# A change to a kernel

A Trainium2 kernel in raw Bass. Each change is traced through the code before it is run; then its result is given, and at the end why.

## The inputs

From the reference program:

~~~python
kernel_name = 'mk_decoder_preln_d1_seqx_r8_6a9439'
~~~

The reference program's inputs, by name, type and shape:

~~~text
x: float32 [4, 256, 128]
ctx_1024: float32 [4, 64, 128]
L0_attn_w_qkv: float32 [128, 384]
L0_attn_ln_w: float32 [128]
L0_attn_w_proj: float32 [128, 128]
L0_xattn_ln_gamma: float32 [128]
L0_xattn_ln_beta: float32 [128]
L0_xattn_w_q: float32 [128, 1024]
L0_xattn_w_kv: float32 [128, 2048]
L0_xattn_w_out: float32 [1024, 128]
L0_xattn_b_out: float32 [128]
L0_xattn_gate: float32 [1]
L0_ffn_router_w: float32 [16, 128]
L0_ffn_bias: float32 [16]
L0_ffn_gate_w: float32 [16, 128, 128]
L0_ffn_up_w: float32 [16, 128, 128]
L0_ffn_down_w: float32 [16, 128, 128]
L0_ffn_sh_gate_w: float32 [128, 256]
L0_ffn_sh_up_w: float32 [128, 256]
L0_ffn_sh_down_w: float32 [256, 128]
~~~

## The kernel

This version passes the check below. Parts that the changes do not touch are left out, as marked.

~~~python
from contextlib import ExitStack
import concourse.bass as bass
from concourse import mybir
F32 = mybir.dt.float32
F32R = mybir.dt.float32r
ALU = mybir.AluOpType
ACT = mybir.ActivationFunctionType
AX = mybir.AxisListType
P = 128
QUAD = 32
def decoder_layer(
    nc: bass.Bass,
# ... lines 13 to 33 left out
):
    B, T, D = x_in.shape
    NT = B * T // P
    TPB = T // P
    LS = 32
    HD = 8
# ... lines 40 to 43 left out
    VA = HR * (HD + 1)
    CTX = ctx_in.shape[1]
    INNER = w_q.shape[1]
    DH = 64
    H2 = INNER // DH
    NPAIR = H2 // 2
    E, _, F = gate_w.shape
# ... lines 51 to 55 left out
    CHUNK = 512
    NCH = B * T // CHUNK
    TPC = CHUNK // P
# ... lines 59 to 64 left out
    with ExitStack() as ctx:
        def sb(name, shape, dt=F32):
            return ctx.enter_context(nc.sbuf_tensor(name, shape, dt))
        def sem(name):
            return ctx.enter_context(nc.semaphore(name))
        bank = [ctx.enter_context(nc.psum_tensor(f"bank{i}", [P, 512], F32)) for i in range(4, 8)]
        wide = ctx.enter_context(nc.psum_tensor("wide", [P, 4, 512], F32))
        bank = [wide[:, i, :] for i in range(4)] + [b[:, :] for b in bank]
        wqkv_sb = sb("wqkv_sb", [P, 3 * D])
        wproj_sb = sb("wproj_sb", [P, D])
        wq_sb = sb("wq_sb", [P, INNER])
        wkv_sb = sb("wkv_sb", [P, 2 * INNER])
        wout_sb = sb("wout_sb", [P, NPAIR, D])
# ... lines 78 to 80 left out
        bias_b = sb("bias_b", [P, D])
        rowb = sb("rowb", [P, D + E + 1])
        rw_sb = sb("rw_sb", [E, D])
        rwT = sb("rwT", [P, E])
        ctx_sb = sb("ctx_sb", [P, 2, D])
# ... lines 86 to 88 left out
        dn_shared = sb("dn_shared", [P, NSH, D])
# ... lines 90 to 94 left out
        half = sb("half", [P, 2])
        tgate = sb("tgate", [P, 1])
        x = sb("x", [P, NT, D])
# ... lines 98 to 101 left out
        xn = sb("xn", [P, 3, 2, D])
        xnT = sb("xnT", [P, 2, P])
        sq = sb("sq", [P, 2, D])
# ... lines 105 to 107 left out
        qkn = sb("qkn", [P, 2, 2, D])
# ... lines 109 to 114 left out
        p1T = sb("p1T", [P, NR, P])
        rs1 = sb("rs1", [P, H1])
        yn = sb("yn", [P, H1, HD])
# ... lines 118 to 125 stand in the diff
        s2 = sb("s2", [P, H2, CTX])
        mx2 = sb("mx2", [P, 2, H2])
        p2 = sb("p2", [P, 3, H2, CTX])
        sum2 = sb("sum2", [P, 2, H2])
        rs2 = sb("rs2", [P, 2, H2])
        p2T = sb("p2T", [P, NPAIR, P])
# ... lines 132 to 134 left out
        eneg = sb("eneg", [P, NT, E])
        score = sb("score", [P, NT, E])
        biased = sb("biased", [P, NT, E])
        r_a = sb("r_a", [P, NT, E])
        r_b = sb("r_b", [P, NT, E])
        r_c = sb("r_c", [P, NT, E])
# ... lines 141 to 149 left out
        combine = sb("combine", [P, NT, E])
        zero_col = sb("zero_col", [P, 2])
        keep = sb("keep", [P, NT, E])
        nmean = sb("nmean", [P, 3, NT, 1])
        w_rows_sb = sb("w_rows_sb", [P, NCH, P])
# ... lines 155 to 161 stand in the diff
        aw = [vbd[:, n, :, :, :, :].rearrange("p g r h d -> p (g r h d)")[:, 0:CHUNK] for n in range(3)]
        x_in_s = [sem(f"x_loaded{i}") for i in range(NT)]
# ... lines 164 to 170 left out
        wout_l = sem("wout_loaded")
# ... lines 172 to 174 left out
        rows_st = sem("weight_rows_stored")
        dn_l = sem("dn_loaded")
# ... lines 177 to 184 stand in the diff
        ident_r = sem("ident_ready")
        const_r = sem("const_ready")
# ... lines 187 to 189 left out
        tg_r = sem("tgate_ready")
# ... lines 191 to 203 left out
        qkn_s = sem("qk_normed")
# ... lines 205 to 209 left out
        sm1_s = sem("masked1")
# ... lines 211 to 217 left out
        yn_s = sem("y_normed")
        yTp_s = sem("y_transposed")
        yT_s = sem("yT_copied")
        o1_s = sem("proj_done")
# ... lines 222 to 227 stand in the diff
        sub2_s = sem("sub2")
        p2_s = sem("exp2")
# ... lines 230 to 260 left out
        T1, QK, FOLD, PV = bank[4], bank[5], bank[6], bank[7]
        VCOL, QKTCOL = P, 2 * P
# ... lines 263 to 265 left out
        ONE_PAIR = 4
# ... lines 267 to 270 left out
            same = [n for n in range(k + 1) if routed(n) and (n in BY_VECTOR) == (k in BY_VECTOR)]
            return (awv_s if k in BY_VECTOR else awp_s), len(same)
# ... lines 273 to 279 stand in the diff
            return same[-1] if same else None
        def gu_of(n):
            return gu_shared[:, n, :, :] if n < NSH else gu_routed[:, n - NSH, :, :]
        def dn_of(n):
            return dn_shared[:, n, :] if n < NSH else dn_routed[(n - NSH) * 2 // E][:, (n - NSH) % (E // 2), :]
        T1_TURNS = [("rw", 0), ("xn2", 0), ("xn2", 1), ("xn2", 2), ("xn2", 3), ("xn2", 4), ("x3", 0),
                    ("logits", 0), ("xn2", 5), ("x3", 1), ("logits", 1), ("xn2", 6), ("x3", 2), ("logits", 2),
                    ("xn2", 7), ("x3", 3), ("logits", 3), ("x3", 4), ("logits", 4), ("x3", 5), ("logits", 5),
                    ("x3", 6), ("logits", 6), ("x3", 7), ("logits", 7), ("rows", 0), ("rows", 1)]
        def t1_read(turn):
            kind, t = turn
            return {"xn2": xn2T_s, "x3": x3T_s, "logits": eneg_s, "rw": rwT_s, "rows": rows_s}[kind], t + 1
        def t1_free(kind, t):
# ... lines 293 to 304 stand in the diff
            xt = x_in.rearrange("b (n p) d -> (b n) p d", p=P)
            ot = out.rearrange("b (n p) d -> (b n) p d", p=P)
            def load_x(a, b):
                sp.dma_start(x[:, a:b, :], xt[a:b].rearrange("n p d -> p n d")).then_inc(x_in_s[a], 16)
            def load_spread(k):
                c, e = k // NE, k % NE - NSH
                r = loads_before(k)
                if e == 0:
                    sp.wait_ge(rows_st, 16 * TPC * (c + 1))
                if r < SPREAD:
                    sp.wait_ge(f_copied, unit_no[("kv", NPAIR - 1)] + 1)
                else:
                    used = [n for n in range(k) if routed(n)][r - SPREAD]
                    sp.wait_ge(*weighted(used))
                sp.dma_start(spread[:, r % SPREAD, :, :],
                             w_rows[c, e].partition_broadcast(P)).then_inc(sp_l[r % SPREAD], 16)
            def store_rows(c):
                sp.wait_ge(rows_s, c + 1)
                for t in range(TPC):
                    sp.dma_start(w_rows[c, :, t, :], w_rows_sb[E * t:E * (t + 1), c, :]).then_inc(rows_st, 16)
            def store_half():
                sp.wait_ge(fin_s, 1)
                sp.dma_start(ot[0:TPC].rearrange("n p d -> p n d"), x[:, 0:TPC, :]).then_inc(stored, 16)
            def store_tile(t):
                sp.wait_ge(fin_s, 2 + t - TPC)
                sp.dma_start(ot[t], x[:, t, :]).then_inc(stored, 16)
            load_x(0, 1)
            sp.dma_start(wqkv_sb[:, :], w_qkv).then_inc(wqkv_l, 16)
            load_x(1, 2)
            sp.dma_start(lnw_col[:, :], ln_w.rearrange("(p o) -> p o", o=1)).then_inc(small_l, 16)
            load_x(2, 4)
            sp.dma_start(ctx_sb[:, :, :], ctx_in.rearrange("(n c) s d -> (c s) n d", c=2)).then_inc(ctx_l, 16)
            sp.dma_start(wq_sb[:, :], w_q).then_inc(wq_l, 16)
            load_x(4, NT)
            sp.dma_start(wkv_sb[:, :], w_kv).then_inc(wkv_l, 16)
            sp.dma_start(gamma_col[:, :], gamma.rearrange("(p o) -> p o", o=1)).then_inc(small_l, 16)
            sp.dma_start(beta_col[:, :], beta.rearrange("(p o) -> p o", o=1)).then_inc(small_l, 16)
            sp.dma_start(bias_b[:, :], b_out.partition_broadcast(P)).then_inc(row_l, 16)
            sp.dma_start(rowb[:, D:D + E], router_bias.partition_broadcast(P)).then_inc(rowb_r, 16)
            sp.dma_start(rowb[:, D + E:D + E + 1], gate.partition_broadcast(P)).then_inc(rowb_r, 16)
            sp.dma_start(wproj_sb[:, :], w_proj).then_inc(wproj_l, 16)
            sp.dma_start(wout_sb[:, :, :], w_out.rearrange("(j p) d -> p j d", p=P)).then_inc(wout_l, 16)
            sp.dma_start(rw_sb[:, :], router_w).then_inc(rw_l, 16)
# ... lines 348 to 358 stand in the diff
                sp.dma_start(gu_routed[:, es, 1, :], up_w[es].rearrange("e d f -> d e f")).then_inc(gu_l[1 + g], 16)
            store_rows(0)
# ... lines 361 to 368 left out
            for t in range(TPC, NT, 2):
                store_tile(t)
            sp.wait_ge(stored, 16 * (1 + TPC))
        @block.gpsimd
        def _(pool):
            def norm_scale(n, t, scale, eps):
                pool.wait_ge(mv_s[n], t + 1)
                pool.tensor_scalar(ve[:, n, t, :], mv[:, n, t, 1:2], scale, eps, ALU.mult, ALU.add).then_inc(ve_s[n], 1)
                if n > 0:
                    pool.tensor_scalar(nmean[:, n, t, :], mv[:, n, t, 0:1], -1.0, 0.0,
                                       ALU.mult, ALU.add).then_inc(nm_s[n], 1)
                pool.wait_ge(ve_s[n], t + 1)
                pool.tensor_tensor(rstd[:, n, t, :], ve[:, n, t, :], half[:, 0:1], ALU.pow).then_inc(rstd_s[n], 1)
            def norm_p2(t):
                pool.wait_ge(rs2_s, t + 1)
                pool.tensor_tensor(p2[:, t % 3, :, :], p2[:, t % 3, :, :],
                                   rs2[:, t % 2, :].unsqueeze(2).to_broadcast([P, H2, CTX]), ALU.mult).then_inc(pn2_s, 1)
            def norm_apply(n, t):
# ... lines 387 to 390 left out
                pool.tensor_scalar(xn[:, n, t % 2, :], x[:, t, :], nmean[:, n, t, :], rstd[:, n, t, :],
                                   ALU.add, ALU.mult).then_inc(xn_s[n], 1)
            pool.memset(half[:, :], -0.5).then_inc(zeroed, 1)
# ... lines 394 to 419 left out
            def norm_scale_rest():
                pool.wait_ge(mv_s[0], NT)
                pool.tensor_scalar(ve[:, 0, 3:NT, :], mv[:, 0, 3:NT, 1:2], 1.0, LN_EPS,
                                   ALU.mult, ALU.add).then_inc(ve_s[0], 1)
                pool.wait_ge(ve_s[0], 4)
                pool.tensor_tensor(rstd[:, 0, 3:NT, :], ve[:, 0, 3:NT, :],
                                   half[:, 0:1].unsqueeze(1).to_broadcast([P, NT - 3, 1]),
# ... lines 427 to 442 left out
            def rms(t):
                pool.wait_ge(ss_s, 2 * (t + 1))
# ... lines 445 to 459 stand in the diff
            def split_hi(n):
                pool.wait_ge(gu_l[0 if n < NSH else 1 + (n - NSH) * LOADS // E], 32)
                pool.tensor_tensor(gu_hi[:, n, :, :], gu_of(n),
                                   zero_col[:, :].unsqueeze(2).to_broadcast([P, 2, F]), ALU.add).then_inc(wsplit_hi, 1)
# ... lines 464 to 467 left out
            def weigh(k):
# ... lines 469 to 472 left out
                    pool.wait_ge(y_s, k - 2)
                pool.tensor_tensor(aw[k % 3], act[k % 4],
# ... lines 475 to 504 stand in the diff
            norm_scale(1, 3, 1.0 + LN_EPS, LN_EPS * LN_EPS)
            rms(7)
# ... lines 507 to 581 left out
        def _(sc):
            def gate_tanh():
                sc.wait_ge(rowb_r, 32)
                sc.activation(tgate[:, :], rowb[:, D + E:D + E + 1], ACT.Tanh).then_inc(tg_r, 1)
            def copy_xnT(t):
# ... lines 587 to 589 left out
                sc.copy(xnT[:, t % 2, :], T1[:, 0:P]).then_inc(xnT_s, 1)
            def squares(t):
                sc.wait_ge(qk_s, t + 1)
                for n in range(2):
                    if t >= 1:
                        sc.wait_ge(ss_s, 2 * t)
                    sc.activation(sq[:, n, :], QK[:, n * D:(n + 1) * D], ACT.Square,
                                  accum_out=ss[:, t, n:n + 1]).then_inc(ss_s, 1)
            def scale_qk(t):
# ... lines 599 to 601 left out
                for n in range(2):
                    sc.activation(qkn[:, t % 2, n, :], QK[:, n * D:(n + 1) * D], ACT.Copy,
                                  scale=rqk[:, t, n:n + 1]).then_inc(qkn_s, 1)
            def copy_qkT(t):
# ... lines 606 to 611 left out
                sc.activation(qkT[:, t % 2, :, :].rearrange("p n q -> p (n q)"), T1[:, QKTCOL:QKTCOL + 2 * P], ACT.Copy,
                              scale=lnw_col[:, :]).then_inc(qkT_s, 1)
# ... lines 614 to 619 left out
            def copy_p1T(t):
# ... lines 621 to 623 left out
                sc.copy(p1T[:, :, :].rearrange("p r q -> p (r q)"), PV[:, :]).then_inc(p1Tc_s, 1)
            def copy_yT(t):
# ... lines 626 to 632 stand in the diff
                sc.wait_ge(f_ready, n + 1)
                if kind == "ctx":
                    sc.copy(ctxT[:, :, :].rearrange("p b s -> p (b s)"), FOLD[:, 0:B * CTX]).then_inc(f_copied, 1)
# ... lines 636 to 654 stand in the diff
                    sc.wait_ge(small_l, 48)
                if t >= 2:
                    sc.wait_ge(S2_s, t - 1)
                sc.activation(xn2T[:, t % 2, :], T1[:, 0:P], ACT.Identity, scale=gamma_col[:, :],
                              bias=beta_col[:, :]).then_inc(xn2T_s, 1)
            def exp2(t):
                sc.wait_ge(sub2_s, t + 1)
# ... lines 662 to 665 left out
            def copy_p2T(t, n):
# ... lines 667 to 669 left out
                sc.copy(p2T[:, 4 * n:4 * n + 4, :].rearrange("p j q -> p (j q)"),
                        PT2[n if t < TPC else 1]).then_inc(p2Tc_s, 1)
            def copy_x3T(t):
# ... lines 673 to 676 left out
                sc.copy(x3T[:, t % 2, :], T1[:, P:2 * P]).then_inc(x3T_s, 1)
                sc.wait_ge(x3T_s, t + 1)
                sc.copy(x3hi[:, t * P:(t + 1) * P], x3T[:, t % 2, :]).then_inc(x3hi_s, 1)
            def exp_logits(t):
                sc.wait_ge(lg_s, t + 1)
                sc.activation(eneg[:, t, :], T1[:, 2 * P:2 * P + E], ACT.Exp, scale=-1.0).then_inc(eneg_s, 1)
            def copy_rwT():
                sc.wait_ge(rwT_p, 1)
                sc.copy(rwT[:, :], T1[:, 3 * P:3 * P + E]).then_inc(rwT_s, 1)
            def copy_rows(c):
                sc.wait_ge(rowsT_s, c + 1)
                sc.copy(w_rows_sb[0:TPC * E, c, :], T1[0:TPC * E, 3 * P:4 * P]).then_inc(rows_s, 1)
            def silu(k):
# ... lines 690 to 692 left out
                sc.activation(sil[:, k % 2, :], bank[up_bank(k)], ACT.Silu).then_inc(sil_s, 1)
            def copy_y(c):
# ... lines 695 to 697 left out
                sc.copy(y_sb[:, :], (FOLD, PV)[c]).then_inc(yc_s, 1)
            def store_tile(t):
                sc.wait_ge(fin_s, 2 + t - TPC)
# ... lines 701 to 704 left out
            copy_fold(("ctx", 0))
            copy_qkT(0)
            copy_xnT(1)
            copy_fold(("wq", 0))
            copy_fold(("wq", 1))
            squares(1)
            gate_tanh()
            scale_qk(1)
# ... lines 713 to 719 stand in the diff
            copy_p1T(0)
            copy_fold(("kv", 1))
# ... lines 722 to 728 stand in the diff
            copy_p1T(1)
            copy_fold(("kv", 2))
# ... lines 731 to 737 stand in the diff
            copy_p1T(2)
            copy_fold(("kv", 3))
# ... lines 740 to 746 stand in the diff
            copy_p1T(3)
            copy_fold(("kv", 4))
# ... lines 749 to 755 stand in the diff
            copy_p1T(4)
            copy_fold(("kv", 5))
# ... lines 758 to 764 stand in the diff
            copy_p1T(5)
# ... lines 766 to 794 stand in the diff
            copy_xn2T(4)
            exp2(2)
# ... lines 797 to 877 left out
        def _(dve):
            def norm_stats(n, t):
                if n > 0:
                    dve.wait_ge((res1_s, res2_s)[n - 1], t + 1)
# ... lines 882 to 904 left out
            def mask1(t):
# ... lines 906 to 911 left out
                dve.tensor_tensor(s.rearrange("p (r h) k -> p r h k", r=NR),
                                  wide[:, :, 0:P].rearrange("p r (h k) -> p r h k", h=HR),
                                  causal[:, :].unsqueeze(1).unsqueeze(1).to_broadcast([P, NR, HR, LS]),
                                  ALU.add).then_inc(sm1_s, 1)
            def max1_sub(t):
                s = s1[:, t % 2, :, :]
                dve.wait_ge(sm1_s, t + 1)
# ... lines 919 to 922 left out
            def norm_y(t):
                y = PV[:, 0:NR * VA].rearrange("p (h d) -> p h d", d=HD + 1)
                dve.wait_ge(y1_s, t + 1)
                if t >= 1:
                    dve.wait_ge(yn_s, t)
# ... lines 928 to 930 left out
                    dve.wait_ge(yTp_s, t)
                dve.tensor_tensor(yn[:, :, :], y[:, :, 0:HD], rs1[:, :].unsqueeze(2).to_broadcast([P, H1, HD]),
# ... lines 933 to 939 stand in the diff
                if t >= 2:
                    dve.wait_ge(sub2_s, t - 1)
# ... lines 942 to 945 left out
                dve.tensor_tensor(s2[:, :, :], s, mx2[:, t % 2, :].unsqueeze(2).to_broadcast([P, H2, CTX]),
                                  ALU.subtract).then_inc(sub2_s, 1)
            def softmax2_sum(t):
                dve.wait_ge(p2_s, t + 1)
                dve.tensor_reduce(sum2[:, t % 2, :], p2[:, t % 3, :, :], AX.X, ALU.add).then_inc(sum2_s, 1)
# ... lines 951 to 954 left out
            def residual2(t):
                dve.wait_ge(o2_s, t + 1)
                dve.wait_ge(xn_s[1], t + 1)
                dve.tensor_tensor(x[:, t, :], OUT2[:, 0:D], x[:, t, :], ALU.add).then_inc(res2_s, 1)
# ... lines 959 to 971 left out
            def tiles(c):
                return slice(c * TPC, (c + 1) * TPC), [P, TPC, E], [P, TPC, NGRP, NGRP]
            def biased_scores(c):
# ... lines 975 to 980 left out
                then(dve.tensor_scalar(r_a[:, ts, :], eneg[:, ts, :], 1.0, None, ALU.add))
# ... lines 982 to 1029 left out
            def choose_experts(c):
# ... lines 1031 to 1039 left out
                then(dve.tensor_reduce(need[:, ts], r_b[:, ts, :], AX.X, ALU.add))
                then(dve.tensor_tensor_scan(r_c[:, ts, :].rearrange("p t e -> p (t e)"),
                                            keep[:, ts, :].rearrange("p t e -> p (t e)"),
                                            biased[:, ts, :].rearrange("p t e -> p (t e)"), 0.0, ALU.mult, ALU.add))
            def chosen_scores(c):
                ts, ev, gg = tiles(c)
                all_before()
                then(dve.tensor_tensor(r_c[:, ts, :], r_c[:, ts, :], need[:, ts].unsqueeze(2).to_broadcast(ev),
                                       ALU.add))
# ... lines 1049 to 1052 left out
                then(dve.tensor_tensor(r_b[:, ts, :], r_b[:, ts, :], r_c[:, ts, :], ALU.add))
# ... lines 1054 to 1056 left out
                then(dve.tensor_reduce(wsum[:, ts], r_b[:, ts, :], AX.X, ALU.add))
            def expert_weights(c):
                ts, ev, gg = tiles(c)
                all_before()
                then(dve.tensor_scalar(wsum[:, ts], wsum[:, ts], 1e-20, None, ALU.add))
# ... lines 1062 to 1072 left out
            def head_mask():
                dve.wait_ge(headsel_r, 2)
                dve.tensor_reduce(hmask[:, :], headsel[:, :].rearrange("p (r h) -> p h r", r=NR), AX.X,
# ... lines 1076 to 1084 stand in the diff
                if k >= 4:
                    dve.wait_ge(y_s, k - 3)
                dve.tensor_tensor(act[k % 4], sil[:, k % 2, :], bank[up_bank(k) + 1], ALU.mult).then_inc(g_s, 1)
# ... lines 1088 to 1095 left out
            def add_y():
                dve.wait_ge(yt_s, 1)
                xs = x[:, 0:TPC, :].rearrange("p t d -> p (t d)")
                dve.tensor_tensor(xs, QK, xs, ALU.add).then_inc(fin_s, 1)
            def add_last(m):
                dve.wait_ge(last_s, m + 1)
                dve.tensor_tensor(x[:, TPC + m, :], LAST[m][:, 0:D], x[:, TPC + m, :], ALU.add).then_inc(fin_s, 1)
            norm_stats(0, 0)
            norm_stats(0, 1)
# ... lines 1105 to 1111 stand in the diff
            norm_stats(0, 3)
            norm_stats(0, 4)
            norm_stats(0, 5)
# ... lines 1115 to 1297 left out
        def _(pe):
            def keep_busy(times):
                for _ in range(times):
                    pe.transpose(PV[:, 0:P], ident[:, :], ident[:, :])
            def transpose_xn(n, t, dst):
# ... lines 1303 to 1307 left out
                pe.transpose(dst, xn[:, n, t % 2, :], ident[:, :]).then_inc(xT_s[n], 1)
            def project_qkv(t):
# ... lines 1310 to 1312 left out
                if t >= 1:
                    pe.wait_ge(qkn_s, 2 * t)
                pe.matmul(QK[:, 0:2 * D], xnT[:, t % 2, :], wqkv_sb[:, 0:2 * D],
                          start=True, stop=True).then_inc(qk_s, 1)
            def project_v(t):
# ... lines 1318 to 1320 left out
                wv = wqkv_sb[:, 2 * D:3 * D].rearrange("p (r h d) -> p r h d", r=NR, h=HR)
                for g in range(NG):
                    for h in range(HR):
                        last = pe.matmul(T1[QUAD * h:QUAD * (h + 1), VCOL + QUAD * g:VCOL + QUAD * (g + 1)],
                                         xnT[:, t % 2, LS * g:LS * (g + 1)], wv[:, :, h, :], start=True, stop=True)
                last.then_inc(v_s, 1)
            def transpose_qk(t):
                pe.wait_ge(qkn_s, 2 * (t + 1))
                pe.wait_ge(vbd_s, t + 1)
                for n in range(2):
                    last = pe.transpose(T1[:, QKTCOL + n * P:QKTCOL + (n + 1) * P], qkn[:, t % 2, n, :], ident[:, :])
                last.then_inc(qkTp_s, 1)
            def scores1(t):
                pe.wait_ge(qkT_s, t + 1)
# ... lines 1335 to 1340 stand in the diff
                        last = pe.matmul(wide[QUAD * g:QUAD * (g + 1), r, 0:P],
                                         qkT[rows, t % 2, 0, LS * g:LS * (g + 1)],
                                         kbd[rows, t % 2, g, :, :].rearrange("p h k -> p (h k)"), start=True, stop=True)
                last.then_inc(S1_s, 1)
# ... lines 1345 to 1351 stand in the diff
            def values1(t):
                pe.wait_ge(p1Tc_s, t + 1)
                pe.wait_ge(vbd_s, t + 1)
                for r in range(NR):
                    for g in range(NG):
                        last = pe.matmul(PV[QUAD * g:QUAD * (g + 1), r * VA:(r + 1) * VA],
                                         p1T[:, r, LS * g:LS * (g + 1)],
                                         vbd[:, t % 3, g, r, :, :].rearrange("p h d -> p (h d)"), start=True, stop=True)
# ... lines 1360 to 1379 stand in the diff
                    for m in range(2):
                        last = pe.transpose(FOLD[:, m * P:(m + 1) * P], ctx_sb[:, m, :], ident[:, :])
                elif kind == "wq":
                    pe.wait_ge(wq_l, 16)
# ... lines 1384 to 1417 stand in the diff
                for n in range(2):
                    last = pe.matmul(wide[:, scores_bank(t) + n, :], xn2T[:, t % 2, :], fold_b[:, n * 512:(n + 1) * 512],
                                     start=True, stop=True)
                last.then_inc(S2_s, 1)
# ... lines 1422 to 1429 stand in the diff
                    m = 2 * (4 * n + j)
                    last = pe.transpose(PT2[n if t < TPC else 1][:, j * P:(j + 1) * P],
                                        p2[:, t % 3, m:m + 2, :].rearrange("p h k -> p (h k)"), ident[:, :])
                last.then_inc(p2T_s, 1)
            def output2(t, half_no):
# ... lines 1435 to 1441 left out
                for j in range(half_no * NPAIR // 2, (half_no + 1) * NPAIR // 2):
                    last = pe.matmul(OUT2[:, 0:D], p2T[:, j, :], vo_fold[:, j, b, :],
                                     start=(j == 0), stop=(j == NPAIR - 1))
                if half_no == 1:
                    last.then_inc(o2_s, 1)
            def logits(t):
# ... lines 1448 to 1451 left out
                pe.matmul(T1[:, 2 * P:2 * P + E], x3T[:, t % 2, :], rwT[:, :], start=True, stop=True).then_inc(lg_s, 1)
            def transpose_rw():
                pe.wait_ge(rw_l, 16)
                pe.wait_ge(*t1_free("rw", 0))
                pe.transpose(T1[:, 3 * P:3 * P + E], rw_sb[:, :], ident[0:E, 0:E]).then_inc(rwT_p, 1)
            def transpose_rows(c):
                pe.wait_ge(comb_s, c + 1)
                pe.wait_ge(*t1_free("rows", c))
                pe.transpose(T1[0:TPC * E, 3 * P:4 * P], combine[:, c * TPC:(c + 1) * TPC, :]
                             .rearrange("p t e -> p (t e)"), ident[:, :]).then_inc(rowsT_s, 1)
            def product(m, k):
                c, n = k // NE, k % NE
                lo, hi = gu_lo[:, n, m, :], gu_hi[:, n, m, :]
                cols = slice(c * CHUNK, (c + 1) * CHUNK)
                dst = bank[up_bank(k) + m]
                pe.matmul(dst, lo, x3hi[:, cols], start=True, stop=False)
                pe.matmul(dst, hi, x3lo[:, cols], start=False, stop=False)
                return pe.matmul(dst, hi, x3hi[:, cols], start=False, stop=True)
            def gate(k):
                c, n = k // NE, k % NE
                pe.wait_ge(wsplit_lo, n + 1)
                if n == 0:
                    pe.wait_ge(x3lo_s, TPC * (c + 1))
# ... lines 1475 to 1481 stand in the diff
                pe.wait_ge(wsplit_lo, n + 1)
                if n == 0:
                    pe.wait_ge(x3lo_s, TPC * (c + 1))
# ... lines 1485 to 1491 stand in the diff
                if k == 0:
                    pe.wait_ge(dn_l, 16)
                    pe.wait_ge(p2Tc_s, 2 * TPC - 1)
# ... lines 1495 to 1504 left out
                pe.matmul((FOLD, PV)[c], dn_of(n), rhs, start=(n == 0), stop=(n == NE - 1 or k == NK - 2)).then_inc(y_s, 1)
            def turn_y():
                pe.wait_ge(yc_s, 1)
                pe.wait_ge(res2_s, NT)
                for m in range(TPC):
                    last = pe.transpose(QK[:, m * D:(m + 1) * D], y_sb[:, m * P:(m + 1) * P], ident[:, :])
                last.then_inc(yt_s, 1)
            def turn_last():
# ... lines 1513 to 1516 left out
                for m in range(TPC):
                    pe.matmul(LAST[m][:, 0:D], y_sb[:, m * P:(m + 1) * P], ident[:, :], start=True, stop=False)
            def down_last():
                k = NK - 1
                pe.wait_ge(*weighted(k))
                for m in range(TPC):
                    pe.matmul(LAST[m][:, 0:D], aw[k % 3][:, m * P:(m + 1) * P], dn_of(NE - 1),
# ... lines 1524 to 1529 left out
            fold(("ctx", 0))
            transpose_qk(0)
            fold(("wq", 0), halves=(0,))
            transpose_xn(0, 1, T1[:, 0:P])
            fold(("wq", 0), halves=(1,))
# ... lines 1535 to 1643 stand in the diff
            scores2(3)
            output2(0, 0)
# ... lines 1646 to 1829 left out
~~~

## The check

Each version is built for the chip and then run in the instruction-level simulator with its race detector on. The run must end, and the outputs must be finite and agree with the reference within bounds. A version can fail by a data race, a semaphore race, a deadlock, NaN or inf, wrong values, a read of memory that it has not written, or a refusal by the build. The simulator fills memory that was never written with NaN and refuses most reads of bytes that still belong to an earlier tile.

## Change 1, to the kernel above

~~~diff
--- before.py
+++ after.py
@@ -118,8 +118,7 @@
         yT = sb("yT", [P, P])
         ctxT = sb("ctxT", [P, B, CTX])
         wqT = sb("wqT", [P, NPAIR, D])
-        k2 = sb("k2", [P, 2, B, 2, CTX])
-        v2 = sb("v2", [P, NPAIR, B, 2, CTX])
+        kv = sb("kv", [P, NPAIR, 2, B, CTX])
         qk_fold = sb("qk_fold", [P, B, NPAIR, 2 * CTX])
         vo_fold = sb("vo_fold", [P, NPAIR, B, D])
         xn2T = sb("xn2T", [P, 2, P])
@@ -155,7 +154,7 @@
         y_sb = sb("y_sb", [P, CHUNK])
         w_rows = nc.dram_tensor("w_rows", (NCH, E, TPC, P), F32, kind="Internal").ap()
         spread = wkv_sb[:, :].rearrange("p (s t q) -> p s t q", s=SPREAD, t=TPC)
-        gu_routed = v2[:, :, :, :, :].rearrange("p j b h s -> p (j b h s)").rearrange("p (e m f) -> p e m f", e=E, m=2)
+        gu_routed = kv[:, :, :, :, :].rearrange("p j n b s -> p (j n b s)").rearrange("p (e m f) -> p e m f", e=E, m=2)
         dn_routed = [wq_sb[:, :].rearrange("p (e d) -> p e d", d=D), wqT[:, :, :]]
         sil = kbd[:, :, :, :, :].rearrange("p n g h k -> p n (g h k)")
         act = [s1[:, n, :, :].rearrange("p h k -> p (h k)") for n in range(2)] + [p1[:, n, :] for n in range(2)]
@@ -177,8 +176,6 @@
         stored = sem("stored")
         zeroed = sem("zeroed")
         vbd_zero = sem("vbd_zeroed")
-        k2_zero = sem("k2_zeroed")
-        v2_zero = sem("v2_zeroed")
         late_r = sem("late_constants")
         qmask_r = sem("qmask_ready")
         nm_s = [sem(f"nmean{i}") for i in range(3)]
@@ -222,6 +219,10 @@
         res1_s = sem("residual1")
         f_ready = sem("fold_ready")
         f_copied = sem("fold_copied")
+        a_ready = sem("query_key_fold_ready")
+        a_copied = sem("query_key_fold_copied")
+        vw_ready = sem("value_out_fold_ready")
+        vw_copied = sem("value_out_fold_copied")
         xn2T_s = sem("xn2T_copied")
         S2_s = sem("scores2")
         mx2_s = sem("max2")
@@ -273,7 +274,7 @@
         def loads_before(k):
             return sum(routed(n) for n in range(k))
         def up_bank(k):
-            return 2 if k < ONE_PAIR else 2 * ((k - ONE_PAIR) % 2)
+            return 0 if k < ONE_PAIR else 2 * ((k - ONE_PAIR + 1) % 2)
         LAST = [QK, T1, FOLD, bank[up_bank(NK - 2)]]
         def bank_user(k):
             same = [n for n in range(k) if up_bank(n) == up_bank(k)]
@@ -293,12 +294,21 @@
             n = T1_TURNS.index((kind, t))
             return t1_read(T1_TURNS[n - 1]) if n else (qkT_s, NT)
         def scores_bank(t):
-            return 2 * (t % 2) if t < TPC else 0
-        UNITS = [("ctx", 0), ("wq", 0), ("wq", 1)] + [(kind, j) for j in range(NPAIR - 1) for kind in ("kv", "A")] + \
-            [("kv", NPAIR - 1), ("A", NPAIR - 1)] + [("VW", j) for j in range(NPAIR)]
+            return 2 * ((t + 1) % 2) if t < TPC else 2
+        UNITS = [("ctx", 0), ("wq", 0), ("wq", 1)] + [("kv", j) for j in range(NPAIR)]
         unit_no = {u: n for n, u in enumerate(UNITS)}
-        def fold_bank(u):
-            return QK if u[0] == "VW" and u[1] % 2 == 1 else FOLD
+        VW_BANKS = [(FOLD, QK), (PV, FOLD), (QK, PV), (FOLD, QK)]
+        WIDE_TURNS = [("scores", 0), ("A", 0), ("scores", 1), ("A", 1), ("y", 0), ("out", 0), ("scores", 2),
+                      ("A", 2), ("y", 1), ("out", 1), ("scores", 3), ("A", 3), ("y", 2), ("out", 2), ("scores", 4),
+                      ("A", 4), ("y", 3), ("out", 3), ("scores", 5), ("A", 5), ("y", 4), ("out", 4), ("scores", 6),
+                      ("A", 6), ("y", 5), ("out", 5), ("scores", 7), ("A", 7), ("y", 6), ("out", 6), ("y", 7),
+                      ("out", 7)]
+        def wide_before(turn, kind):
+            return sum(k == kind for k, _ in WIDE_TURNS[:WIDE_TURNS.index(turn)])
+        def fold_slot(h, j):
+            half = qk_fold[:, 0, j, h * CTX:(h + 1) * CTX]
+            pair = 2 * INNER + (CTX if h == 0 else -CTX)
+            return bass.AP(half.tensor, half.offset, [half.ap[0], [pair, 2], [INNER, 2], [1, CTX]])
         block = ctx.enter_context(nc.Block())
         @block.sync
         def _(sp):
@@ -348,11 +358,11 @@
             sp.dma_start(gu_shared[:, :, 0, :], sh_gate_w.rearrange("d (n f) -> d n f", n=NSH)).then_inc(gu_l[0], 16)
             sp.dma_start(gu_shared[:, :, 1, :], sh_up_w.rearrange("d (n f) -> d n f", n=NSH)).then_inc(gu_l[0], 16)
             sp.dma_start(dn_shared[:, :, :], sh_down_w.rearrange("(e f) d -> f e d", f=F)).then_inc(dn_l, 16)
-            sp.wait_ge(f_ready, unit_no[("A", NPAIR - 1)] + 1)
+            sp.wait_ge(a_ready, NPAIR)
             for m in range(2):
                 es = slice(m * E // 2, (m + 1) * E // 2)
                 sp.dma_start(dn_routed[m], down_w[es].rearrange("e f d -> f e d")).then_inc(dn_l, 16)
-            sp.wait_ge(f_ready, len(UNITS))
+            sp.wait_ge(vw_ready, NPAIR // 2)
             for g in range(LOADS):
                 es = slice(g * E // LOADS, (g + 1) * E // LOADS)
                 sp.dma_start(gu_routed[:, es, 0, :], gate_w[es].rearrange("e d f -> d e f")).then_inc(gu_l[1 + g], 16)
@@ -445,15 +455,13 @@
                 pool.tensor_scalar(ms[:, t, :], ss[:, t, :], 1.0 / D, RMS_EPS, ALU.mult, ALU.add).then_inc(ms_s, 1)
                 pool.wait_ge(ms_s, t + 1)
                 pool.tensor_tensor(rqk[:, t, :], ms[:, t, :], half[:, :], ALU.pow).then_inc(rqk_s, 1)
-            def zero_v2(j):
-                pool.memset(v2[:, j, :, :, :], 0.0).then_inc(v2_zero, 1)
             def scale_bias():
                 pool.wait_ge(tg_r, 1)
                 pool.wait_ge(row_l, 16)
                 pool.tensor_scalar(bias_b[:, :], bias_b[:, :], tgate[:, :], None, ALU.mult).then_inc(bo_r, 1)
             def add_bias():
                 pool.wait_ge(bo_r, 1)
-                pool.wait_ge(f_copied, unit_no[("VW", 0)] + 1)
+                pool.wait_ge(vw_copied, 2)
                 head0 = vo_fold[0:CTX, 0, :, :]
                 pool.tensor_tensor(head0, head0, bias_b[0:CTX, :].unsqueeze(1).to_broadcast([CTX, B, D]),
                                    ALU.add).then_inc(bo_r, 1)
@@ -475,30 +483,22 @@
                                    spread[:, r % SPREAD, :, :].rearrange("p t q -> p (t q)"), ALU.mult).then_inc(awp_s, 1)
             rms(0)
             build_kbd(0)
-            zero_v2(0)
-            zero_v2(1)
-            zero_v2(2)
             late_constants()
             rms(1)
             norm_scale(0, 2, 1.0, LN_EPS)
             build_kbd(1)
             norm_scale_rest()
-            zero_v2(3)
             rms(2)
             build_kbd(2)
-            zero_v2(4)
             scale_bias()
             rms(3)
             build_kbd(3)
-            zero_v2(5)
             norm_scale(1, 0, 1.0 + LN_EPS, LN_EPS * LN_EPS)
             rms(4)
             build_kbd(4)
-            zero_v2(6)
             norm_scale(1, 1, 1.0 + LN_EPS, LN_EPS * LN_EPS)
             rms(5)
             build_kbd(5)
-            zero_v2(7)
             norm_scale(1, 2, 1.0 + LN_EPS, LN_EPS * LN_EPS)
             rms(6)
             build_kbd(6)
@@ -626,7 +626,7 @@
                 sc.wait_ge(yTp_s, t + 1)
                 if t >= 1:
                     sc.wait_ge(o1_s, t)
-                sc.copy(yT[:, :], PV[:, 2 * P:3 * P]).then_inc(yT_s, 1)
+                sc.copy(yT[:, :], wide[:, 0, P:2 * P]).then_inc(yT_s, 1)
             def copy_fold(u):
                 kind, j = u
                 n = unit_no[u]
@@ -636,19 +636,18 @@
                 elif kind == "wq":
                     sc.activation(wqT[:, 4 * j:4 * j + 4, :].rearrange("p j d -> p (j d)"), FOLD[:, :], ACT.Copy,
                                   scale=float(DH) ** -0.5).then_inc(f_copied, 1)
-                elif kind == "kv":
-                    sc.wait_ge(v2_zero, j + 1)
-                    for m, dst in enumerate((k2, v2)):
-                        for h in range(2):
-                            hs = slice(DH * h, DH * (h + 1))
-                            last = sc.copy(dst[hs, j % 2 if m == 0 else j, :, h, :],
-                                           FOLD[hs, m * B * CTX:(m + 1) * B * CTX].rearrange("p (b s) -> p b s", b=B))
-                    last.then_inc(f_copied, 1)
-                elif kind == "A":
-                    sc.copy(qk_fold[:, :, j, :], FOLD[:, :].rearrange("p (b s) -> p b s", b=B)).then_inc(f_copied, 1)
                 else:
-                    sc.activation(vo_fold[:, j, :, :].rearrange("p b d -> p (b d)"), fold_bank(u), ACT.Copy,
-                                  scale=tgate[:, :]).then_inc(f_copied, 1)
+                    sc.copy(kv[:, j, :, :, :].rearrange("p n b s -> p (n b s)"), FOLD[:, :]).then_inc(f_copied, 1)
+            def copy_A(j, h):
+                sc.wait_ge(a_ready, j + 1)
+                sc.copy(fold_slot(h, j), wide[:, 2 + h, P:P + B * CTX].rearrange("p (c b s) -> p c b s", c=2, b=2)
+                        ).then_inc(a_copied, 1)
+            def copy_VW(g, n):
+                sc.wait_ge(vw_ready, g + 1)
+                sc.wait_ge(tg_r, 1)
+                sc.activation(vo_fold[:, 2 * g:2 * g + 2, 2 * n:2 * n + 2, :],
+                              VW_BANKS[g][n].rearrange("p (j b d) -> p j b d", j=2, b=2), ACT.Copy,
+                              scale=tgate[:, :]).then_inc(vw_copied, 1)
             def copy_xn2T(t):
                 sc.wait_ge(xT_s[1], t + 1)
                 if t == 0:
@@ -713,7 +712,8 @@
             copy_fold(("kv", 0))
             copy_qkT(1)
             copy_xnT(2)
-            copy_fold(("A", 0))
+            copy_A(0, 0)
+            copy_A(0, 1)
             squares(2)
             exp1(0)
             scale_qk(2)
@@ -722,7 +722,8 @@
             copy_qkT(2)
             copy_xnT(3)
             copy_yT(0)
-            copy_fold(("A", 1))
+            copy_A(1, 0)
+            copy_A(1, 1)
             squares(3)
             exp1(1)
             scale_qk(3)
@@ -731,7 +732,8 @@
             copy_qkT(3)
             copy_xnT(4)
             copy_yT(1)
-            copy_fold(("A", 2))
+            copy_A(2, 0)
+            copy_A(2, 1)
             squares(4)
             exp1(2)
             scale_qk(4)
@@ -740,7 +742,8 @@
             copy_qkT(4)
             copy_xnT(5)
             copy_yT(2)
-            copy_fold(("A", 3))
+            copy_A(3, 0)
+            copy_A(3, 1)
             squares(5)
             exp1(3)
             scale_qk(5)
@@ -749,7 +752,8 @@
             copy_qkT(5)
             copy_xnT(6)
             copy_yT(3)
-            copy_fold(("A", 4))
+            copy_A(4, 0)
+            copy_A(4, 1)
             squares(6)
             exp1(4)
             scale_qk(6)
@@ -758,7 +762,8 @@
             copy_qkT(6)
             copy_xnT(7)
             copy_yT(4)
-            copy_fold(("A", 5))
+            copy_A(5, 0)
+            copy_A(5, 1)
             squares(7)
             exp1(5)
             scale_qk(7)
@@ -766,29 +771,31 @@
             copy_fold(("kv", 6))
             copy_qkT(7)
             copy_yT(5)
-            copy_fold(("A", 6))
+            copy_A(6, 0)
+            copy_A(6, 1)
             exp1(6)
             copy_fold(("kv", 7))
             copy_p1T(6)
             copy_rwT()
             copy_xn2T(0)
-            copy_fold(("A", 7))
+            copy_A(7, 0)
+            copy_A(7, 1)
             copy_yT(6)
             exp1(7)
-            copy_fold(("VW", 0))
             copy_xn2T(1)
             copy_p1T(7)
-            copy_fold(("VW", 1))
             copy_yT(7)
-            copy_fold(("VW", 2))
+            copy_VW(0, 0)
+            copy_VW(0, 1)
             exp2(0)
-            copy_fold(("VW", 3))
+            copy_VW(1, 0)
+            copy_VW(1, 1)
+            copy_VW(2, 0)
+            copy_VW(2, 1)
+            copy_VW(3, 0)
+            copy_VW(3, 1)
             copy_xn2T(2)
-            copy_fold(("VW", 4))
-            copy_fold(("VW", 5))
             exp2(1)
-            copy_fold(("VW", 6))
-            copy_fold(("VW", 7))
             copy_xn2T(3)
             copy_p2T(0, 0)
             copy_p2T(0, 1)
@@ -933,7 +940,7 @@
                                   ALU.mult).then_inc(yn_s, 1)
             def residual1(t):
                 dve.wait_ge(o1_s, t + 1)
-                dve.tensor_tensor(x[:, t, :], PV[:, 3 * P:4 * P], x[:, t, :], ALU.add).then_inc(res1_s, 1)
+                dve.tensor_tensor(x[:, t, :], wide[:, 1, P:2 * P], x[:, t, :], ALU.add).then_inc(res1_s, 1)
             def softmax2_max(t):
                 s = wide[:, scores_bank(t):scores_bank(t) + 2, :].rearrange("p b (h k) -> p (b h) k", k=CTX)
                 dve.wait_ge(S2_s, t + 1)
@@ -1076,9 +1083,6 @@
                                   ALU.add).then_inc(hm_r, 1)
                 dve.wait_ge(hm_r, 1)
                 dve.tensor_scalar(hmask[:, :], hmask[:, :], float(HD) ** -0.5, None, ALU.mult).then_inc(hm_r, 1)
-            def zero_k2():
-                for h in range(2):
-                    dve.memset(k2[DH * h:DH * (h + 1), :, :, 1 - h, :], 0.0).then_inc(k2_zero, 1)
             def multiply(k):
                 dve.wait_ge(sil_s, k + 1)
                 dve.wait_ge(u_s, k + 1)
@@ -1105,7 +1109,6 @@
             norm_apply(0, 0)
             zero_vbd()
             head_mask()
-            zero_k2()
             build_vbd(0)
             norm_apply(0, 1)
             norm_stats(0, 2)
@@ -1335,6 +1338,9 @@
                 pe.wait_ge(kbd_s, t + 1)
                 if t >= 1:
                     pe.wait_ge(sm1_s, t)
+                for kind, done, each in (("y", yT_s, 1), ("out", res1_s, 1), ("A", a_copied, 2)):
+                    if wide_before(("scores", t), kind):
+                        pe.wait_ge(done, each * wide_before(("scores", t), kind))
                 for g in range(NG):
                     for r in range(NR):
                         rows = slice(QUAD * r, QUAD * (r + 1))
@@ -1345,7 +1351,7 @@
             def transpose_p1(t):
                 pe.wait_ge(p1_s, t + 1)
                 if t >= 1:
-                    pe.wait_ge(res1_s, t)
+                    pe.wait_ge(yn_s, t)
                 for r in range(NR):
                     last = pe.transpose(PV[:, r * P:(r + 1) * P], p1[:, t % 2, r * P:(r + 1) * P], ident[:, :])
                 last.then_inc(p1T_s, 1)
@@ -1360,20 +1366,23 @@
                 last.then_inc(y1_s, 1)
             def project_y(t):
                 pe.wait_ge(yn_s, t + 1)
-                pe.transpose(PV[:, 2 * P:3 * P], yn[:, :, :].rearrange("p h d -> p (h d)"),
+                pe.wait_ge(sm1_s, wide_before(("y", t), "scores"))
+                if t >= 1:
+                    pe.wait_ge(yT_s, t)
+                pe.transpose(wide[:, 0, P:2 * P], yn[:, :, :].rearrange("p h d -> p (h d)"),
                              ident[:, :]).then_inc(yTp_s, 1)
             def project_out(t):
                 if t == 0:
                     pe.wait_ge(wproj_l, 16)
                 pe.wait_ge(yT_s, t + 1)
-                pe.matmul(PV[:, 3 * P:4 * P], yT[:, :], wproj_sb[:, :], start=True, stop=True).then_inc(o1_s, 1)
+                pe.wait_ge(sm1_s, wide_before(("out", t), "scores"))
+                if t >= 1:
+                    pe.wait_ge(res1_s, t)
+                pe.matmul(wide[:, 1, P:2 * P], yT[:, :], wproj_sb[:, :], start=True, stop=True).then_inc(o1_s, 1)
             def fold(u, halves=(0, 1)):
                 kind, j = u
                 n = unit_no[u]
-                dst = fold_bank(u)
-                if halves[0] == 0 and kind == "VW" and j >= 1:
-                    pe.wait_ge(f_copied, n - 1)
-                elif halves[0] == 0 and n >= 1:
+                if halves[0] == 0 and n >= 1:
                     pe.wait_ge(f_copied, n)
                 if kind == "ctx":
                     pe.wait_ge(ctx_l, 16)
@@ -1384,34 +1393,55 @@
                     for m in range(2 * halves[0], 2 * halves[-1] + 2):
                         last = pe.transpose(FOLD[:, m * P:(m + 1) * P], wq_sb[:, (4 * j + m) * P:(4 * j + m + 1) * P],
                                             ident[:, :])
-                elif kind == "kv":
+                else:
                     pe.wait_ge(wkv_l, 16)
-                    for m in range(2):
+                    for m in halves:
                         last = pe.matmul(FOLD[:, m * B * CTX:(m + 1) * B * CTX],
                                          wkv_sb[:, m * INNER + j * P:m * INNER + (j + 1) * P],
                                          ctxT[:, :, :].rearrange("p b s -> p (b s)"), start=True, stop=True)
-                elif kind == "A":
-                    pe.wait_ge(k2_zero, 2)
-                    for m in halves:
-                        bs = slice(m * B // 2, (m + 1) * B // 2)
-                        last = pe.matmul(FOLD[:, m * B * CTX:(m + 1) * B * CTX], wqT[:, j, :],
-                                         k2[:, j % 2, bs, :, :].rearrange("p b h s -> p (b h s)"),
-                                         start=True, stop=True)
-                else:
-                    pe.wait_ge(wout_l, 16)
-                    if j == 1:
-                        pe.wait_ge(qkn_s, 2 * NT)
-                    for b in range(B):
-                        last = pe.matmul(dst[:, b * D:(b + 1) * D], v2[:, j, b, :, :].rearrange("p h s -> p (h s)"),
-                                         wout_sb[:, j, :], start=True, stop=True)
                 if halves[-1] == 1:
                     last.then_inc(f_ready, 1)
+            def fold_A(j):
+                pe.wait_ge(f_copied, unit_no[("kv", j)] + 1)
+                if wide_before(("A", j), "scores"):
+                    pe.wait_ge(sm1_s, wide_before(("A", j), "scores"))
+                if j >= 1:
+                    pe.wait_ge(a_copied, 2 * j)
+                for h in range(2):
+                    rows = slice(DH * h, DH * (h + 1))
+                    last = pe.matmul(wide[:, 2 + h, P:P + B * CTX], wqT[rows, j, :],
+                                     kv[rows, j, 0, :, :].rearrange("p b s -> p (b s)"), start=True, stop=True)
+                last.then_inc(a_ready, 1)
+            def fold_VW(g):
+                pe.wait_ge(wout_l, 16)
+                pe.wait_ge(f_copied, len(UNITS))
+                pe.wait_ge(qkn_s, 2 * NT)
+                if g == 1:
+                    pe.wait_ge(yn_s, NT)
+                if g >= 1:
+                    pe.wait_ge(vw_copied, 2 * g - 1)
+                if g >= 2:
+                    pe.wait_ge(vw_copied, 2 * g)
+                for j in range(2):
+                    for b in range(2):
+                        for c in range(2):
+                            for h in range(2):
+                                rows = slice(DH * h, DH * (h + 1))
+                                slot = (h + c) % 2
+                                col = (2 * j + b) * D
+                                last = pe.matmul(VW_BANKS[g][c][CTX * slot:CTX * (slot + 1), col:col + D],
+                                                 kv[rows, 2 * g + j, 1, 2 * c + b, :], wout_sb[rows, 2 * g + j, :],
+                                                 start=True, stop=True)
+                last.then_inc(vw_ready, 1)
             def scores2(t):
                 b = t // TPB
                 pe.wait_ge(xn2T_s, t + 1)
                 if t == 0:
                     pe.wait_ge(sm1_s, NT)
-                    pe.wait_ge(f_copied, unit_no[("A", NPAIR - 1)] + 1)
+                    pe.wait_ge(a_copied, 2 * NPAIR)
+                if t == 1:
+                    pe.wait_ge(yT_s, NT)
+                    pe.wait_ge(res1_s, NT)
                 if t >= 2:
                     pe.wait_ge(sub2_s, t - 1 if t <= TPC else t)
                 fold_b = qk_fold[:, b, :, :].rearrange("p j s -> p (j s)")
@@ -1422,8 +1452,8 @@
             def transpose_p2(t, n):
                 pe.wait_ge(pn2_s, t + 1)
                 if t == 0 and n == 0:
-                    pe.wait_ge(res1_s, NT)
-                    pe.wait_ge(f_copied, len(UNITS))
+                    pe.wait_ge(yn_s, NT)
+                    pe.wait_ge(vw_copied, NPAIR)
                 if t >= 1:
                     pe.wait_ge(p2Tc_s, 2 * t + n - 1 if t < TPC else 2 * t + n)
                 for j in range(4):
@@ -1475,7 +1505,7 @@
                 if bank_user(k) is not None:
                     pe.wait_ge(sil_s, bank_user(k) + 1)
                 else:
-                    pe.wait_ge(sub2_s, NT if up_bank(k) == 0 else TPC)
+                    pe.wait_ge(sub2_s, NT if up_bank(k) == 2 else TPC)
                 product(0, k).then_inc(h_s, 1)
             def up(k):
                 c, n = k // NE, k % NE
@@ -1485,7 +1515,7 @@
                 if bank_user(k) is not None:
                     pe.wait_ge(g_s, bank_user(k) + 1)
                 else:
-                    pe.wait_ge(sub2_s, NT if up_bank(k) == 0 else TPC)
+                    pe.wait_ge(sub2_s, NT if up_bank(k) == 2 else TPC)
                 product(1, k).then_inc(u_s, 1)
             def down(k):
                 c, n = k // NE, k % NE
@@ -1535,109 +1565,106 @@
             fold(("wq", 1))
             project_qkv(1)
             project_v(1)
-            fold(("kv", 0))
+            fold(("kv", 0), halves=(0,))
+            fold(("kv", 0), halves=(1,))
             scores1(0)
             transpose_qk(1)
-            fold(("A", 0), halves=(0,))
             transpose_xn(0, 2, T1[:, 0:P])
-            fold(("A", 0), halves=(1,))
+            fold_A(0)
             project_qkv(2)
             project_v(2)
-            fold(("kv", 1))
+            fold(("kv", 1), halves=(0,))
+            fold(("kv", 1), halves=(1,))
             transpose_p1(0)
             scores1(1)
             values1(0)
             transpose_qk(2)
-            fold(("A", 1), halves=(0,))
             transpose_xn(0, 3, T1[:, 0:P])
-            fold(("A", 1), halves=(1,))
+            fold_A(1)
             project_y(0)
             project_qkv(3)
             project_out(0)
             project_v(3)
-            fold(("kv", 2))
+            fold(("kv", 2), halves=(0,))
+            fold(("kv", 2), halves=(1,))
             transpose_p1(1)
             scores1(2)
             values1(1)
             transpose_qk(3)
-            fold(("A", 2), halves=(0,))
             transpose_xn(0, 4, T1[:, 0:P])
-            fold(("A", 2), halves=(1,))
+            fold_A(2)
             project_y(1)
             project_qkv(4)
             project_out(1)
             project_v(4)
-            fold(("kv", 3))
+            fold(("kv", 3), halves=(0,))
+            fold(("kv", 3), halves=(1,))
             transpose_p1(2)
             scores1(3)
             values1(2)
             transpose_qk(4)
-            fold(("A", 3), halves=(0,))
             transpose_xn(0, 5, T1[:, 0:P])
-            fold(("A", 3), halves=(1,))
+            fold_A(3)
             project_y(2)
             project_qkv(5)
             project_out(2)
             project_v(5)
-            fold(("kv", 4))
+            fold(("kv", 4), halves=(0,))
+            fold(("kv", 4), halves=(1,))
             transpose_p1(3)
             scores1(4)
             values1(3)
             transpose_qk(5)
-            fold(("A", 4), halves=(0,))
             transpose_xn(0, 6, T1[:, 0:P])
-            fold(("A", 4), halves=(1,))
+            fold_A(4)
             project_y(3)
             project_qkv(6)
             project_out(3)
             project_v(6)
-            fold(("kv", 5))
+            fold(("kv", 5), halves=(0,))
+            fold(("kv", 5), halves=(1,))
             transpose_p1(4)
             scores1(5)
             values1(4)
             transpose_qk(6)
-            fold(("A", 5), halves=(0,))
             transpose_xn(0, 7, T1[:, 0:P])
-            fold(("A", 5), halves=(1,))
+            fold_A(5)
             project_y(4)
             project_qkv(7)
             project_out(4)
             project_v(7)
-            fold(("kv", 6))
+            fold(("kv", 6), halves=(0,))
+            fold(("kv", 6), halves=(1,))
             transpose_p1(5)
             scores1(6)
             values1(5)
             transpose_qk(7)
-            fold(("A", 6), halves=(0,))
-            fold(("A", 6), halves=(1,))
+            fold_A(6)
             project_y(5)
-            fold(("kv", 7))
+            fold(("kv", 7), halves=(0,))
+            fold(("kv", 7), halves=(1,))
             project_out(5)
             transpose_p1(6)
             scores1(7)
             transpose_rw()
             transpose_xn(1, 0, T1[:, 0:P])
-            fold(("A", 7))
+            fold_A(7)
             values1(6)
             scores2(0)
+            fold_VW(0)
             project_y(6)
-            fold(("VW", 0))
             project_out(6)
             transpose_xn(1, 1, T1[:, 0:P])
             transpose_p1(7)
-            fold(("VW", 1))
             values1(7)
+            project_y(7)
+            project_out(7)
             scores2(1)
-            project_y(7)
-            fold(("VW", 2))
-            project_out(7)
-            fold(("VW", 3))
+            fold_VW(1)
+            fold_VW(2)
+            fold_VW(3)
             transpose_xn(1, 2, T1[:, 0:P])
-            fold(("VW", 4))
             scores2(2)
-            fold(("VW", 5))
-            fold(("VW", 6))
-            fold(("VW", 7))
             transpose_xn(1, 3, T1[:, 0:P])
             transpose_p2(0, 0)
             transpose_p2(0, 1)
~~~

### Trace

1. The diff in order.
   - `k2`, `v2` become `kv` [P, NPAIR, 2, B, CTX], and `gu_routed` aliases `kv`.
   - The zero semaphores go; `a_ready`, `a_copied`, `vw_ready`, `vw_copied` arrive.
   - `up_bank` and `scores_bank` swap the wide pairs. `UNITS` shrinks; `VW_BANKS`, `WIDE_TURNS`, `fold_slot` are new.
   - Sync waits move to `a_ready`, `vw_ready`. Pool loses `zero_v2`, and `add_bias` waits `vw_copied`.
   - Scalar: `copy_yT` reads wide bank 0; `copy_A`, `copy_VW` are new; the order changes.
   - Vector: `residual1` reads wide bank 1; `zero_k2` goes.
   - PE: new waits in `scores1`, `transpose_p1`, `project_y`, `project_out`, `scores2`, `transpose_p2`; `fold_A`, `fold_VW` are new; gate/up waits and the order change.

2. Shapes. The old A copy filled 512 columns with B * 2 * CTX, and old VW filled 512 with B * D at D = 128. So B = 4, CTX = 64, NPAIR = 8, INNER = 1024. `kv` has 8*2*4*64 = 4096 words per partition, as `v2` had, so the `gu_routed` view still fits. `k2` frees 1024 words. One copy of all of FOLD writes `kv[:, j]` completely, keys in m = 0 and values in m = 1, so no zero fill is missing.

3. Does `fold_slot` address the right places? A batch step in `qk_fold` is 8*128 = 1024 = INNER. For h = 0, c = 1 the step is 2048 + 64: batch 2, slot 1. For h = 1, c = 1 it is 2048 - 64 from slot 1: batch 2, slot 0. The slot is (h + c) % 2. The highest element for h = 0, j = 7 is 896 + 2112 + 1024 + 63 = 4095, inside the 4096-word row. Source and destination are both [P, 2, 2, 64].

4. Is the swapped head order undone? `fold_VW` writes partitions CTX * slot with `slot = (h + c) % 2`, from value batch `2 * c + b`. Scores, softmax and `p2` keep slot order, and `transpose_p2` puts slot 0 on partitions 0-63. The product sums matching slots. `add_bias` adds to slot 0 of pair 0; either head's softmax sums to 1 there. Values agree. `copy_VW` reads columns as (j b d), matching `col = (2 * j + b) * D`.

5. Could row tiles collide in one bank? `fold_A` sends rows 0-63 to bank 2 and rows 64-127 to bank 3. `fold_VW` uses (h, slot) = (0,0), (1,1) in the first bank and (0,1), (1,0) in the second. Within one call every bank and quadrant is fed by one row tile, and a later `fold_VW` waits for the copies of the banks it reuses. The Trainium skill's PSUM page reports the measured TensorE collision per bank × quadrant, though it also quotes AWS's warning about different row tiles in one bank. By the measured rule there is no collision; the wider warning leaves a small risk. Every matmul of `fold_A` and `fold_VW` has `start=True, stop=True`, so cleared written-bits harm no open sum among them.

6. Wide banks before the second attention. PE issue is scores 0, A 0, scores 1, A 1, y 0, out 0, scores 2, and so on to scores 7, A 7, y 6, out 6, y 7, out 7; `WIDE_TURNS` agrees.
   - First: `fold_A(0)` waits sm1_s >= 1, so `mask1(0)` has left banks 2 and 3.
   - Middle: `scores1(2)` waits yT_s >= 1, res1_s >= 1, a_copied >= 4 and sm1_s >= 2.
   - Last: `scores1(7)` waits 6, 6, 14 and 7; `project_out(7)` waits sm1_s >= 8 and res1_s >= 7.
   Each reader is finished before PE writes its bank.

7. Did removing res1_s from `transpose_p1` expose PV? The transposed y and projection have left PV. Its last reader is now `norm_y(t-1)`, closed by `yn_s >= t`. The yT buffer still has `sc.wait_ge(o1_s, t)`.

8. Second-attention banks. `scores2(0)` takes banks 2-3 after sm1_s >= 8 and a_copied >= 16. `scores2(1)` takes 0-1 after yT_s and res1_s reach 8. Tile 3 waits sub2_s >= 2. Tile 4 uses bank 2 and waits 3, meaning tile 2 is done. Tile 5 waits 5. Experts k < 4 use banks 0-1 after sub2_s >= 4, while k = 4 takes bank 2 after 8. The bank swap is consistent.

9. VW banks by hand. g = 0 uses FOLD, QK after f_copied >= 11 and qkn_s >= 16. g = 1 uses PV, FOLD after yn_s >= 8 and vw_copied >= 1, the FOLD copy. g = 2 uses QK, PV after 4 copies. g = 3 uses FOLD, QK after 6. The last readers were copies 4 and 5. `transpose_p2` waits for all 8. No reader remains in a rewritten bank.

10. Does a DMA overwrite live data? `wqT` and `wq_sb` are reloaded after a_ready = 8, past the last `fold_A`. `kv` is reloaded after vw_ready = 4. The Trainium skill's tensor-engine page says matmuls complete in program order, so the increment on each group's last matmul covers the group. `add_bias` waits 2 copies, both parts of group 0, so its four batches exist.

11. Can the new order deadlock on scalar and PE? For t = 1, scalar runs `copy_yT(0)` before `copy_A(1, 0)`. PE issues `fold_A(1)` and then `project_y(0)`; neither needs a_copied above 2, already given. `scores1(2)` follows `transpose_p1(1)`, whose exp1(1) sits after `copy_A(1, 1)`. At the end `copy_VW(0, 0)` precedes `exp2(0)`; `fold_VW(1)` needs one copy, and `fold_VW(2)` needs four, obtainable after sub2_s = 1 from the already issued `scores2(0)`. No cycle on these two queues.

12. Can vector or Pool close one? `fold_A(7)` waits sm1_s >= 8 before `values1(6)`, and `scores2(1)` waits res1_s >= 8. norm_y(6) ahead of mask1(7), or softmax2_max(1) ahead of residual1(7), would close a cycle. The vector calls deciding this are left out, as is the place of Pool's `add_bias`. The old `transpose_p1` waits already required res1_s = t before the new `scores1(t + 1)` wait, so that wait adds no demand in the loop.

13. Weighing. Addresses, values, bank reuse and reloads close on printed lines. The riskiest new access is PE writing A in banks 2-3 beside the scores, closed by `pe.wait_ge(sm1_s, wide_before(("A", j), "scores"))`. Residual risk is a cycle through the unprinted queues, then the two row tiles in a VW bank. The forecast is a pass.

Verdict before the run: it passes the check (chance of passing: 77 in 100).

### Result

The version passed the check.

## Why change 1 passed

A near version deadlocked:

~~~text
DeadlockException: Deadlock detected!
simulate(): machine quiescent with 12 timeline(s) still parked — deadlock:
  Core 0: PE waits for ACT, ACT waits for PE.
  Core 0: PE is stuck at I-2619 (EventSemaphore, just before kernel.py:1449): yT_copied (Sem183) is 7 and must be >= 8. ACT I-767 (TensorCopy, kernel.py:629) would add 1, but comes 1 instruction after I-766, where ACT is stuck.
  Core 0: ACT is stuck at I-766 (EventSemaphore, just before kernel.py:629): y_transposed (Sem182) is 7 and must be >= 8. PE I-2688 (Matmult, kernel.py:1372) would add 1, but comes 58 instructions after I-2619, where PE is stuck.
[cut]
~~~

From that version to this one:

~~~diff
--- before.py
+++ after.py
@@ -1658,10 +1658,10 @@
             transpose_p1(7)
             values1(7)
+            project_y(7)
+            project_out(7)
             scores2(1)
             fold_VW(1)
             fold_VW(2)
             fold_VW(3)
-            project_y(7)
-            project_out(7)
             transpose_xn(1, 2, T1[:, 0:P])
             scores2(2)
~~~

The tightest place is the end of attention one. `scores2(1)` takes wide banks 0-1, where `project_y(7)` and `project_out(7)` put their results at columns P to 2 * P. So the change adds `pe.wait_ge(yT_s, NT)` and `pe.wait_ge(res1_s, NT)` at t == 1. These waits can only be met if PE has already issued the two calls. This version does so: `project_y(7)` and `project_out(7)` come directly before `scores2(1)`.

The near version had them after `fold_VW(3)`. Its message shows PE at I-2619 with `yT_copied` at 7, needing 8. ACT at I-766 has `y_transposed` at 7, needing 8, and the matmult that would raise it, I-2688, is 58 instructions behind I-2619 on PE. The rule comes from the code and the message: a wait on an in-order queue cannot depend on a later instruction of that queue.

`fold_VW(1)` needs the same order. It waits for one `vw_copied`, and `copy_VW(0, 0)` stands after `copy_yT(7)` on ACT, so `project_y(7)` must precede it too (not run alone).

The trace in hindsight. The forecast was right. The deadlock guard was only half traced. Step 6 recited "y 7, out 7" and step 8 took 0-1 "after yT_s and res1_s reach 8", which are the right facts. Step 11, where queue order was tested, treated `fold_VW(1)` and `fold_VW(2)` and did not set those waits against the place of `project_y(7)`. Step 13 named the A writes as riskiest, whereas the neighbouring version failed at `scores2(1)`. Step 12 rested on left-out vector and Pool calls; the pass settles that no cycle runs through them. The row-tile doubt in steps 5 and 13 is settled for the simulator only; on a chip it rests on the measured bank × quadrant rule of the skill page."}

To carry over. When scratch results move into banks that a later phase reuses, and that phase gains full-count waits, check that the last producer feeding each wait is issued earlier on the waiting engine's queue, following the chain through the other engine.
